# A change to a kernel

A Trainium2 kernel in raw Bass. Each change is traced through the code before it is run; then its result is given, and at the end why.

## The inputs

From the reference program:

~~~python
kernel_name = 'mk_macaron_d2_jaxref_r8_4e11c7'
~~~

The reference program's inputs, by name, type and shape:

~~~text
L0_attn_hidden_states: float32 [1, 1024, 512]
L0_attn_w_qkv: float32 [768, 512]
L0_attn_b_qkv: float32 [768]
L0_attn_w_dense: float32 [512, 512]
L0_attn_b_dense: float32 [512]
L0_ffn_gate_w: float32 [16, 512]
L0_ffn_bias: float32 [16]
L0_ffn_Wg: float32 [16, 256, 512]
L0_ffn_Wu: float32 [16, 256, 512]
L0_ffn_Wd: float32 [16, 512, 256]
L0_ffn_Sg: float32 [256, 512]
L0_ffn_Su: float32 [256, 512]
L0_ffn_Sd: float32 [512, 256]
L1_attn_Wqkv: float32 [512, 384]
L1_attn_bqkv: float32 [384]
L1_attn_Wo: float32 [128, 512]
L1_attn_bo: float32 [512]
L1_ffn_up: float32 [16, 32, 128]
L1_ffn_down: float32 [16, 128, 32]
L1_ffn_perm: int32 [512]
~~~

## The kernel

This version passes the check below. Parts that the changes do not touch are left out, as marked.

~~~python
from contextlib import ExitStack
import concourse.bass as bass
from concourse import mybir
ALU = mybir.AluOpType
ACT = mybir.ActivationFunctionType
AX = mybir.AxisListType
F32 = mybir.dt.float32
F32R = mybir.dt.float32r
BF16 = mybir.dt.bfloat16
I32 = mybir.dt.int32
U32 = mybir.dt.uint32
P = 128
S = 1024
H = 512
T = S // P
KT = H // P
CH = 512
NCH = S // CH
EPS = 1e-5
E = 16
TOPK = 4
# ... lines 22 to 25 left out
W_COLS = GU_COLS + IT * H
RING = 8
AHEAD = 6
IN_XN = 3
OUTS = 4
NB = (S * TOPK + E * (P - 1)) // P
RAW = 5
# ... lines 33 to 35 left out
ROW = H + E
HEADS, KV, HD = 32, 8, 16
QPK = HEADS // KV
WQ = (HEADS + 2 * KV) * HD
ROUTE_COLS = 2 * T - 1 + TOPK + E
# ... lines 41 to 58 left out
    def load_x(self, eng, rows, second=False):
# ... lines 60 to 131 left out
    def __init__(self, sem, name="norm", turned_only=False):
# ... lines 133 to 167 left out
def moe_layer(m, name):
# ... lines 169 to 171 left out
    with ExitStack() as ctx:
        def sb(what, shape, dt=F32):
            return ctx.enter_context(nc.sbuf_tensor(f"{name}_{what}", shape, dt))
        def sem(what):
            return m.semaphore(f"{name}_{what}")
# ... lines 177 to 196 left out
        def load_raw(eng, slot, e):
            at = slot * W_COLS
            eng.dma_start(raw[:, at:at + GU_COLS], m.dram["w_gu"][e]).then_inc(raw_in[slot], 16)
            eng.dma_start(raw[:, at + GU_COLS:at + W_COLS], m.dram["w_down"][e]).then_inc(raw_in[slot], 16)
        with ExitStack() as part:
            def sb(what, shape, dt=F32):
                return part.enter_context(nc.sbuf_tensor(f"{name}_{what}", shape, dt))
            def pb(what, shape, dt=F32):
                return part.enter_context(nc.psum_tensor(f"{name}_{what}", shape, dt))
# ... lines 206 to 214 left out
            consts = sb("consts", [P, ROUTE_COLS])
# ... lines 216 to 227 left out
            before = sb("before", [P, P], BF16)
# ... lines 229 to 240 left out
            at, n_place, n_block = T * E * E, T * TOPK * P, T * TOPK * NB
# ... lines 242 to 268 left out
            POOL_TILES = 3
# ... lines 270 to 430 left out
            def _(dve):
# ... lines 432 to 444 left out
                row = index_row[:, :]
# ... lines 446 to 517 left out
                def mark_places():
                    dve.wait_ge(within_done, 1)
                    rest = T - POOL_TILES
# ... lines 521 to 572 left out
def routed_blocks(m, name, sem, xn_rows, acc_rows, raw, raw_in, load_raw, down_w,
                  silu, z, zt_hi, zt_lo, token_of, expert_of, raw_at, first_of, gathered, rows_out):
    nc = m.nc
    with ExitStack() as ctx:
        def sb(what, shape, dt=F32):
            return ctx.enter_context(nc.sbuf_tensor(f"{name}_{what}", shape, dt))
        def pb(what, shape, dt=F32):
            return ctx.enter_context(nc.psum_tensor(f"{name}_{what}", shape, dt))
        out_rows = [m.xn[:, s, :] for s in range(OUTS)]
        xn_half = m.xn[:, OUTS:T, :].rearrange("p t h -> p (t h)")
        rows = [xn_half[:, s * ROW:(s + 1) * ROW] for s in range(IN_XN)] + m.in_spare
# ... lines 584 to 682 left out
        def _(pe):
            def step(b, c):
                s = c % 2
                if there(b):
                    at = pe.value_load(raw_at[0:1, bass.ds(b, 1)], min_val=0, max_val=(RAW - 1) * W_COLS)
# ... lines 688 to 727 left out
        def _(act):
            def step(b, c):
                s = c % 2
                if there(b + 1):
                    expert = act.value_load(expert_of[0:1, bass.ds(b + 1, 1)], min_val=1, max_val=E)
                    at = act.value_load(raw_at[0:1, bass.ds(b + 1, 1)], min_val=0, max_val=(RAW - 1) * W_COLS)
# ... lines 734 to 755 left out
                if there(b + 2):
# ... lines 757 to 759 left out
                    ks, tokens = halves(s)
# ... lines 761 to 776 left out
        def _(dve):
            def step(b, c):
# ... lines 779 to 781 left out
                if there(b + 1):
                    at = dve.value_load(raw_at[0:1, bass.ds(b + 1, 1)], min_val=0, max_val=(RAW - 1) * W_COLS)
# ... lines 784 to 795 left out
                if there(b + 2):
                    ks, tokens = halves(s)
# ... lines 798 to 824 left out
def butterfly_layer(m, name, out):
    nc = m.nc
    HEADS, DH, M = 16, 32, 128
    QH = P // DH
    TC = CH // P
    with ExitStack() as ctx:
        def sb(what, shape, dt=F32):
            return ctx.enter_context(nc.sbuf_tensor(f"{name}_{what}", shape, dt))
        def pb(what, shape, dt=F32):
            return ctx.enter_context(nc.psum_tensor(f"{name}_{what}", shape, dt))
        def sem(what):
            return m.semaphore(f"{name}_{what}")
# ... lines 837 to 851 left out
        UNITS = NCH * KT
# ... lines 853 to 879 left out
        def _(pe):
# ... lines 881 to 908 left out
            for u in range(UNITS + 1):
# ... lines 910 to 912 left out
                if u < UNITS:
                    c, j = divmod(u, KT)
                    pe.wait_ge(io_read, u + 1)
                    for r in range(QH):
                        if u >= 1 and r % 2 == 0:
                            pe.wait_ge(gelu_done, 2 * u - 1 + r // 2)
                        rows = slice(DH * r, DH * (r + 1))
# ... lines 920 to 935 left out
        def _(act):
            for t in range(T):
                hi_tile(m, act, nm, dn[t % 2], t)
                if out is None and t == TC:
                    act.wait_ge(m.early_in, FULL_IN)
                    nc.scalar.copy(m.full.w_hi[:, :, :], w_raw[:, :, :]).then_inc(m.early_half, 1)
                    nc.scalar.copy(m.full.wo_hi[:, :], wo_raw[:, :]).then_inc(m.early_half, 1)
            for u in range(UNITS + 1):
# ... lines 944 to 949 left out
                if u >= 1:
                    c, j = divmod(u - 1, KT)
                    act.wait_ge(dn_done, u)
                    nc.scalar.copy(d_hi[:, j, c * CH:(c + 1) * CH], dn[(u - 1) % 2][:, :]).then_inc(d_hi_done, 1)
        @block.vector
        def _(dve):
# ... lines 956 to 973 left out
            for u in range(UNITS + 1):
# ... lines 975 to 977 left out
                if u >= 1:
                    c, j = divmod(u - 1, KT)
                    dve.wait_ge(d_hi_done, u)
                    nc.vector.tensor_tensor(d_lo[:, j, c * CH:(c + 1) * CH], dn[(u - 1) % 2][:, :],
                                            d_hi[:, j, c * CH:(c + 1) * CH].bitcast(F32), ALU.subtract).then_inc(d_lo_done, 1)
# ... lines 983 to 986 left out
def full_attention_layer(m, name):
# ... lines 988 to 990 left out
    with ExitStack() as ctx:
        def sb(what, shape, dt=F32):
            return ctx.enter_context(nc.sbuf_tensor(f"{name}_{what}", shape, dt))
        def pb(what, shape, dt=F32):
            return ctx.enter_context(nc.psum_tensor(f"{name}_{what}", shape, dt))
        def sem(what):
            return m.semaphore(f"{name}_{what}")
# ... lines 998 to 1009 left out
        sc = [pb(f"sc{s}", [P, S]) for s in range(2)]
# ... lines 1011 to 1018 left out
        sc_done, top_done, bias_done, prob_done = sem("sc_done"), sem("top_done"), sem("bias_done"), sem("prob_done")
        pt_done, low_keys, high_keys = sem("pt_done"), sem("low_keys"), sem("high_keys")
        inv_done = sem("inv_done")
        TC = CH // P
        PROJ = 3 * NCH
        Q, K, V = range(3)
        PAIR = 2 * P
# ... lines 1026 to 1029 left out
        READ = [(a == V, sum((b == V) == (a == V) for b, _ in UNIT[:u + 1])) for u, (a, _) in enumerate(UNIT)]
# ... lines 1031 to 1042 left out
        def _(pe):
            def project(u):
# ... lines 1045 to 1048 left out
                if u >= 2:
                    before, number = READ[u - 2]
                    pe.wait_ge(vt_read if before else qk_read, number)
# ... lines 1052 to 1061 left out
            def scores(t):
                if t >= 2:
                    pe.wait_ge(prob_done, t - 1)
                rows = slice(t * P, (t + 1) * P)
# ... lines 1066 to 1069 left out
                last.then_inc(sc_done, 1)
# ... lines 1071 to 1078 left out
            def attend(h):
                pe.wait_ge(low_keys, 2 * h + 2)
                pe.wait_ge(high_keys, 2 * h + 2)
                at = h * PAIR % CH
# ... lines 1083 to 1086 left out
            def output(t):
# ... lines 1088 to 1093 left out
                rows = slice(t * P, (t + 1) * P)
                product(nc, out_bank(t), [(o_hi[:, rows], o_lo[:, rows], wo_hi[:, :], wo_lo[:, :])]).then_inc(y_done, 1)
# ... lines 1096 to 1116 left out
        def _(act):
# ... lines 1118 to 1142 left out
            def upper(c):
                act.wait_ge(attended, (c + 1) * CH // PAIR)
                nc.scalar.copy(o_hi[:, c * CH:(c + 1) * CH], pj[c][:, :]).then_inc(o_hi_done, 1)
            act.wait_ge(vt_done, 1)
            nc.scalar.copy(v[:, 0:CH], pt[:, 0:CH]).then_inc(v_done, 1)
# ... lines 1148 to 1156 left out
        def _(dve):
            def lower_half(u):
# ... lines 1159 to 1163 left out
                nc.vector.scalar_tensor_tensor(out=qk_lo[a][:, cols], in0=pj[u % 2][:, :], scalar=b_qkv[:, a:a + 1],
                                               in1=qk_hi[a][:, cols].bitcast(F32), op0=ALU.add, op1=ALU.subtract).then_inc(qk_read, 1)
# ... lines 1166 to 1172 left out
            def maximum(t):
                dve.wait_ge(sc_done, t + 1)
                nc.vector.tensor_reduce(top[:, t:t + 1], sc[t % 2][:, :], AX.X, ALU.max).then_inc(top_done, 1)
# ... lines 1176 to 1181 left out
            def lower(c):
                dve.wait_ge(o_hi_done, c + 1)
                cols = slice(c * CH, (c + 1) * CH)
                nc.vector.tensor_tensor(o_lo[:, cols], pj[c][:, :], o_hi[:, cols].bitcast(F32), ALU.subtract).then_inc(o_read, 1)
# ... lines 1186 to 1198 left out
            for t in range(T):
# ... lines 1200 to 1202 left out
                next_moments(m, dve, x_done, t + 1, t)
                if t == 1:
                    lower(1)
# ... lines 1206 to 1227 stand in the diff
                return ctx.enter_context(nc.sbuf_tensor(f"{name}_{what}", shape, dt))
            def pb(what, shape, dt=F32):
                return ctx.enter_context(nc.psum_tensor(f"{name}_{what}", shape, dt))
# ... lines 1231 to 1235 left out
            swap = sb("swap", [P, P], F32R)
            q_hi = [sb(f"q_hi{s}", [P, CH], F32R) for s in range(2)]
            q_lo = [sb(f"q_lo{s}", [P, CH], F32R) for s in range(2)]
# ... lines 1239 to 1247 stand in the diff
            rot = [pb(f"rot{s}", [P, CH]) for s in range(2)]
            nm = NormSems(sem, turned_only=m.have_stats)
            c_in, swap_done, v_init = sem("c_in"), sem("swap_done"), sem("v_init")
# ... lines 1251 to 1258 stand in the diff
            UNITS = FEATS * NCH
            TURN = [n for n in range(UNITS) if n % FEATS < FEATS - 1]
            number = {n: r for r, n in enumerate(TURN)}
            KEYS = [r for r, n in enumerate(TURN) if n % FEATS == 0]
# ... lines 1263 to 1265 left out
            with nc.Block() as block:
                @block.sync
                def _(sp):
                    sp.dma_start(b_qkv[:, :], m.dram["b_qkv"]).then_inc(c_in, 16)
                    sp.dma_start(cos[:, :], m.dram["cos"]).then_inc(c_in, 16)
                    sp.dma_start(sin[:, :], m.dram["sin"]).then_inc(c_in, 16)
                    m.clear_stale(sp)
# ... lines 1273 to 1286 stand in the diff
                def _(pool):
                    rstd_gpsimd(m, pool, nm)
                    for n in range(UNITS + 3):
                        if n - 1 in number:
# ... lines 1291 to 1306 stand in the diff
                        c, j = divmod(n, FEATS)
                        if n == 0:
# ... lines 1309 to 1311 left out
                        if n - 2 in number:
                            pe.wait_ge(cos_done, number[n - 2] + 1)
                        elif n >= 2:
                            pe.wait_ge(v_read, v_units(n - 2))
                        cols = slice(c * CH, (c + 1) * CH)
                        feats = slice(j * P, (j + 1) * P)
                        product(nc, pj[n % 2][:, :], [(w_hi[:, k, feats], w_lo[:, k, feats], m.xt_hi[:, k, cols],
                                                       m.xt_lo[:, k, cols]) for k in range(KT)]).then_inc(pj_done, 1)
                    def rotate(n):
                        r = number[n]
# ... lines 1322 to 1336 left out
                    for n in range(2, UNITS + 1):
                        if n < UNITS:
                            unit(n)
                        if n - 1 in number:
                            rotate(n - 1)
                    pe.wait_ge(v_read, NCH)
                    for t in range(T):
                        last = nc.tensor.transpose(xp[t * P // CH][:, t * P % CH:t * P % CH + P],
                                                   vt[:, t * P:(t + 1) * P], m.ident[:, :])
                    last.then_inc(vt_done, 1)
                @block.scalar
                def _(act):
                    def read(n):
                        c, j = divmod(n, FEATS)
                        act.wait_ge(pj_done, n + 1)
                        if n in number:
                            r = number[n]
# ... lines 1354 to 1358 left out
                            nc.scalar.activation(vt[:, c * CH:(c + 1) * CH], pj[n % 2][:, :], ACT.Identity,
                                                 bias=b_qkv[:, j:j + 1]).then_inc(v_read, 1)
# ... lines 1361 to 1371 stand in the diff
                            hi_tile(m, act, nm, xp[(HALF_T + 1) % 2], HALF_T + 1)
                            hi_tile(m, act, nm, xp[(HALF_T + 2) % 2], HALF_T + 2)
                        if n == 1:
                            hi_tile(m, act, nm, xp[(HALF_T + 3) % 2], HALF_T + 3)
                        if n - 2 in number:
                            r = number[n - 2]
# ... lines 1378 to 1388 stand in the diff
                        dve.wait_ge(nm.summed, t + 1)
                        nc.vector.bn_stats(out=m.stats[:, t, :], in_=m.x[:, t, :]).then_inc(nm.stats, 1)
# ... lines 1391 to 1393 left out
                    def normal(t):
                        dve.wait_ge(nm.rstd, t + 1)
                        nc.vector.tensor_scalar(m.xn[:, t, :], m.x[:, t, :], m.mean_var[:, t, 0:1], m.rstd[:, t:t + 1],
                                                ALU.subtract, ALU.mult).then_inc(nm.xn, 1)
                    def lo(t):
                        lo_tile(m, dve, nm, xp[t % 2], t)
                    def straight(n):
                        c, j = divmod(n, FEATS)
                        r = number[n]
                        dve.wait_ge(hi_done, r + 1)
                        nc.vector.scalar_tensor_tensor(out=q_lo[r % 2][:, :], in0=pj[n % 2][:, :], scalar=b_qkv[:, j:j + 1],
                                                       in1=q_hi[r % 2][:, :].bitcast(F32), op0=ALU.add,
                                                       op1=ALU.subtract).then_inc(lo_done, 1)
                        if r >= 2:
                            dve.wait_ge(turned_done, r - 1)
                        nc.vector.scalar_tensor_tensor(out=with_cos[r % 2][:, :], in0=pj[n % 2][:, :], scalar=b_qkv[:, j:j + 1],
                                                       in1=cos[:, c * CH:(c + 1) * CH], op0=ALU.add, op1=ALU.mult).then_inc(cos_done, 1)
                    def crossed(n):
                        c = n // FEATS
                        r = number[n]
# ... lines 1414 to 1424 stand in the diff
                        stats(t)
                        moments(t)
# ... lines 1427 to 1436 left out
                    normal(T - 1)
                    lo(T - 2)
# ... lines 1439 to 1457 stand in the diff
                return ctx.enter_context(nc.sbuf_tensor(f"{name}_{what}", shape, dt))
            def pb(what, shape, dt=F32):
                return ctx.enter_context(nc.psum_tensor(f"{name}_{what}", shape, dt))
            wd_hi = outer.enter_context(nc.sbuf_tensor(f"{name}_wd_hi", [P, KT, H], F32R))
            wd_lo = outer.enter_context(nc.sbuf_tensor(f"{name}_wd_lo", [P, KT, H], F32R))
# ... lines 1463 to 1469 stand in the diff
            warm = sb("warm", [1, 1])
            top = sb("top", [P, T, QPK])
# ... lines 1472 to 1489 stand in the diff
            sc_done, exp_done, v_ready, pv_done = sem("sc_done"), sem("exp_done"), sem("v_ready"), sem("pv_done")
            masked, no_later_in = sem("masked"), sem("no_later_in")
            po_read, out_turn, inv_done, ctx_done = sem("po_read"), sem("out_turn"), sem("inv_done"), sem("ctx_done")
            MAX_UNITS = [(t, kc, h) for c in range(NCH) for t in range((c + 1) * TC - 1, c * TC - 1, -1)
                         for kc in range(c + 1) for h in range(QPK)]
            NMU = len(MAX_UNITS)
            HALF0 = sum(t < TC for t, _, _ in MAX_UNITS)
            STEPS = [(0, kb) for kb in range(TC)] + [(1, half * TC + kb) for kb in range(TC) for half in range(2)]
            NS = len(STEPS)
# ... lines 1499 to 1532 stand in the diff
                        base = gn * sum(NEG_OPS) + sum(NEG_OPS[:h])
                        k = 0
                        pool.wait_ge(mx_read, gn * NMU + (NMU if h else HALF0))
                        source = top[:, h * TC:(h + 1) * TC, :]
                        nc.gpsimd.tensor_scalar(neg[:, :, :], source, -1.0, None, ALU.mult).then_inc(neg_chain, 1)
                        k += 1
                        pool.wait_ge(neg_chain, base + k)
                        if some(gn * NCH + h - 1):
                            pool.wait_ge(neg_turn, gn * NCH + h - 1)
# ... lines 1542 to 1559 stand in the diff
                        pool.wait_ge(pv_done, g * NS + 1)
                        nc.gpsimd.tensor_copy(v_now[:, :, :], v_all[:, :, g:g + 1, :].rearrange(
                            "p t a d -> p t (a d)")).then_inc(v_ready, 1)
                    def mask(g, u):
                        c, kb = STEPS[u]
                        o = kb * P - c * CH
                        pool.wait_ge(exp_done, g * (NS * QPK) + ((u + 1) * QPK + BANKS))
                        nc.gpsimd.affine_select(prob[u % 2][:, :, o:o + P], prob[u % 2][:, :, o:o + P], [[0, QPK], [1, P]],
                                                ALU.is_ge, 0.0, base=0, channel_multiplier=-1).then_inc(masked, 1)
                    def prepare_dense(g):
                        if g == 0:
                            pool.wait_ge(dense_in, 32)
                        if g == KT // 2:
                            pool.wait_ge(dense_in, 48)
                        if g < KT:
                            raw = wd_raw[:, g % (KT // 2), :]
                            nc.gpsimd.tensor_copy(wd_hi[:, g, :], raw).then_inc(wd_half, 1)
                            pool.wait_ge(wd_half, g + 1)
                            nc.gpsimd.tensor_tensor(wd_lo[:, g, :], raw, wd_hi[:, g, :].bitcast(F32),
                                                    ALU.subtract).then_inc(wd_ready, 1)
                        nc.gpsimd.tensor_tensor(m.x[:, g, :], m.x[:, g, :], b_out[:, :], ALU.add).then_inc(x_biased, 1)
                    def group(g, first, more):
                        if not first:
                            split_maxima(g, 1)
                        values(g)
                        for u in range(NS):
                            if u in DIAGONAL:
                                mask(g, u)
                            if u == 1 and not first:
                                put_maxima(g, 1)
                            if u == C0 - 1 and more:
                                split_maxima(g + 1, 0)
                            if u == C0 + 2 and more:
# ... lines 1593 to 1599 stand in the diff
                    split_maxima(0, 1)
                    put_maxima(0, 1)
                    for g in range(KV):
                        group(g, g == 0, g < KV - 1)
                @block.tensor
                def _(pe):
                    def maximum(gn, i):
# ... lines 1607 to 1636 stand in the diff
                        if u in DIAGONAL:
                            pe.wait_ge(masked, g * len(DIAGONAL) + (DIAGONAL.index(u) + 1))
                        else:
                            pe.wait_ge(exp_done, g * (NS * QPK) + ((u + 1) * QPK + BANKS))
                        if u == 0:
                            pe.wait_ge(v_ready, g + 1)
                        if kb == 0:
                            pe.wait_ge(po_read, g * NCH + (c + 1))
                        o = max(0, kb * P - c * CH)
                        for h in range(QPK):
                            last = nc.tensor.matmul(po[2 * HD * h:2 * HD * (h + 1), o:CH], v_now[:, kb, :],
                                                    prob[u % 2][:, h, o:CH], start=(kb == 0), stop=(kb == (c + 1) * TC - 1))
                        last.then_inc(pv_done, 1)
                    def turn_output(g, c):
                        pe.wait_ge(po_read, g * NCH + (c + 2))
                        for u in range(TC):
                            last = nc.tensor.transpose(small_f[:, u * P:(u + 1) * P], out_t[:, u * P:(u + 1) * P], m.ident[:, :])
# ... lines 1654 to 1659 stand in the diff
                                scores(g, u, h)
                                if more:
                                    maximum(g + 1, UPS * u + h)
                                if h == 2 and u >= 1:
                                    values(g, u - 1)
                                elif h == 2 and not first:
                                    values(g - 1, NS - 1)
                            if u == 1 and not first:
                                pe.wait_ge(ctx_done, g * NCH)
                                turn_maxima(g, 1)
                            if u == 2 and not first:
                                pe.wait_ge(neg_read, g * NCH + 2)
                                turn_output(g - 1, 1)
                            if u == C0 + 1 and more:
                                pe.wait_ge(ctx_done, g * NCH + 1)
                                turn_maxima(g + 1, 0)
                            if u == C0 + 4:
                                if more:
                                    pe.wait_ge(neg_read, g * NCH + NCH + 1)
                                else:
                                    pe.wait_ge(ctx_done, g * NCH + 1)
# ... lines 1681 to 1697 stand in the diff
                @block.scalar
                def _(act):
                    def read_maxima(gn, h):
                        act.wait_ge(neg_turn, gn * NCH + h + 1)
                        if not isinstance(gn, int) or gn:
                            act.wait_ge(neg_in[h], gn * (16 * MROWS))
                        nc.scalar.copy(neg_turned[h][:, :], small[0:MROWS * QPK, 0:CH]).then_inc(neg_read, 1)
                    def read_output(g, c):
                        act.wait_ge(pv_done, g * NS + ((C0, NS)[c] + 1))
                        act.wait_ge(out_turn, g * NCH + (c + 1))
                        nc.scalar.copy(out_t[:, :], po[:, :]).then_inc(po_read, 1)
                    def group(g, first, more):
                        for u in range(NS):
                            c, kb = STEPS[u]
                            o = max(0, kb * P - c * CH)
                            if some(g * NS + u):
                                act.wait_ge(pv_done, g * NS + u)
                            for h in range(QPK):
                                act.wait_ge(sc_done, g * (NS * QPK) + (u * QPK + h + 1))
                                nc.scalar.activation(prob[u % 2][:, h, o:CH], sc[(u * QPK + h) % BANKS][:, o:CH], ACT.Exp,
                                                     scale=SCALE).then_inc(exp_done, 1)
                                if u == 2 and h == 0 and not first:
                                    read_maxima(g, 1)
                            if u == 0 and not first:
                                read_output(g - 1, 1)
                            if u == C0:
# ... lines 1724 to 1731 stand in the diff
                    group(0, True, True)
                    with act.Fori(1, KV - 1) as g:
                        group(g, False, True)
                    group(KV - 1, False, False)
                    read_output(KV - 1, 1)
                @block.vector
                def _(dve):
                    def maximum(gn, i):
                        t, kc, h = MAX_UNITS[i]
                        w = min(CH, (t + 1) * P - kc * CH)
                        if i == 0 and some(gn):
                            dve.wait_ge(neg_done, gn * NCH - 1)
                        if i == HALF0 and some(gn):
                            dve.wait_ge(neg_done, gn * NCH)
                        dve.wait_ge(mx_done, gn * NMU + (i + 1))
                        found = mx[i % BANKS][:, 0:w]
                        if t * P >= (kc + 1) * CH:
                            nc.vector.tensor_reduce(top_low[:, t - TC, h:h + 1], found, AX.X, ALU.max).then_inc(mx_read, 1)
                            return
                        if kc:
                            dve.wait_ge(mx_read, gn * NMU + (i - QPK + 1))
                        least = top_low[:, t - TC, h:h + 1] if kc else LEAST
                        nc.vector.tensor_tensor_reduce(found, found, no_later[:, CH - w:CH], 1.0, least, ALU.add, ALU.max,
                                                       top[:, t, h:h + 1]).then_inc(mx_read, 1)
                    def normalise(g, c):
                        dve.wait_ge(out_turn, g * NCH + (c + 2))
                        o = small_f.rearrange("p (t h d) -> p t h d", t=TC, h=QPK)
                        nc.vector.reciprocal(inv[:, :, :], o[:, :, :, HD]).then_inc(inv_done, 1)
                        dve.wait_ge(inv_done, g * NCH + c + 1)
                        nc.vector.tensor_tensor(m.xn[:, c * TC:(c + 1) * TC, bass.ds(g * (QPK * HD), QPK * HD)].rearrange(
                            "p t (h d) -> p t h d", h=QPK), o[:, :, :, 0:HD],
                            inv[:, :, :].unsqueeze(3).broadcast_to([P, TC, QPK, HD]), ALU.mult).then_inc(ctx_done, 1)
                    def group(g, first, more):
                        for u in range(NS):
                            if more:
                                for i in range(UPS):
                                    maximum(g + 1, UPS * u + i)
                            if u == 3 and not first:
                                normalise(g - 1, 1)
                            if u == C0 + 5:
                                normalise(g, 0)
# ... lines 1773 to 1780 left out
        with ExitStack() as ctx:
            def sb(what, shape, dt=F32):
                return ctx.enter_context(nc.sbuf_tensor(f"{name}_{what}", shape, dt))
            def pb(what, shape, dt=F32):
                return ctx.enter_context(nc.psum_tensor(f"{name}_{what}", shape, dt))
# ... lines 1786 to 1789 left out
            with nc.Block() as block:
                @block.tensor
                def _(pe):
                    pe.wait_ge(wd_ready, KT)
                    for t in range(T + 1):
                        if t < T:
                            transpose_tile(m, pe, cm, xp[t % 2], t, ready=False)
                        if t >= 1:
# ... lines 1798 to 1800 left out
                            rows = slice((t - 1) * P, t * P)
# ... lines 1802 to 1839 left out
def program(nc, m_in, out, stages):
# ... lines 1841 to 1846 left out
    m.dram = m_in
    layers = {"moe": moe_layer, "causal": causal_attention_layer, "full": full_attention_layer}
    with ExitStack() as ctx:
        def sb(what, shape, dt=F32):
            return ctx.enter_context(nc.sbuf_tensor(what, shape, dt))
# ... lines 1852 to 1855 left out
        m.ident = sb("ident", [P, P])
# ... lines 1857 to 1870 left out
        with nc.Block() as block:
# ... lines 1872 to 1876 left out
            def _(sp):
                sp.dma_start(m.ident[:, :], m.dram["identity"]).then_inc(ident_in, 16)
                m.load_x(sp, m.dram["hidden"])
# ... lines 1880 to 1882 left out
        early = ExitStack()
        for n, stage in enumerate(stages):
            if stage == "moe" and stages[n + 1] == "causal":
# ... lines 1886 to 1892 stand in the diff
                m.tables = ButterflyTables(sb)
            if stage == "butter" and stages[n + 1:n + 2] == ("full",):
                m.full = FullWeights(sb)
# ... lines 1896 to 1903 stand in the diff
            m.have_stats = stage != "moe"
            if m.have_stats:
                m.carried += T
STAGES = ("moe", "causal", "moe", "butter", "full", "butter")
# ... lines 1908 to 1979 left out
~~~

## The check

Each version is built for the chip and then run in the instruction-level simulator with its race detector on. The run must end, and the outputs must be finite and agree with the reference within bounds. A version can fail by a data race, a semaphore race, a deadlock, NaN or inf, wrong values, a read of memory that it has not written, or a refusal by the build. The simulator fills memory that was never written with NaN and refuses most reads of bytes that still belong to an earlier tile. The race detector takes semaphore waits and drains, with what follows from them, as order. Queue order serves between TensorE's matmuls and transposes, except in the row-tile case below; on another engine it does not order a compute instruction's write after an earlier compute instruction's read, whatever the distance. It also counts as data races, when nothing orders them, two engines on one PSUM bank and 32-partition quadrant, reads included; two matmuls from different row tiles of one tiling mode into one bank and quadrant; and two Pool instructions in which different Q7 cores both read or both write the same 16 partitions, the cores being counted from each operand's start partition. A wait on an engine's compute instruction covers its earlier compute instructions. Most reads of SBUF or PSUM bytes last written under another tensor's name are refused, padding included.

## Change 1, to the kernel above

~~~diff
--- before.py
+++ after.py
@@ -1206,22 +1206,32 @@
                 if t >= 1:
                     next_normal(m, dve, t - 1)
             next_normal(m, dve, T - 1)
-def causal_attention_layer(m, name, split):
+def causal_attention_layer(m, name):
     nc = m.nc
     HD, KV, QPK = 16, 8, 4
     HEADS = KV * QPK
     SCALE = 1.0 / HD
     QK_ROWS = (KV + HEADS) * HD
-    Q_PART = (0, 0, 1, 0, 1, 2)
-    K_PART = (0, 1, 0, 2, 1, 0)
-    STACK = len(Q_PART) * HD
-    MROWS = 3
+    Q_PART = (0, 0, 1)
+    K_PART = (0, 1, 0)
+    MROWS = 2
+    MAX_AT = 2 * HD
+    SCORE_ROWS = slice(0, 3 * HD + MROWS)
+    MAXIMA_ROWS = slice(64, 64 + 3 * HD)
+    IN_SCORES = (0, HD, 2 * HD + MROWS)
+    IN_MAXIMA = (64, 64 + HD, 64 + 2 * HD)
     with ExitStack() as outer:
         def sem(what):
             return m.semaphore(f"{name}_{what}")
-        parts_dram = nc.dram_tensor(f"{name}_parts", [3, QK_ROWS, S], BF16, kind="Internal").ap()
-        v_all, ks, ident = m.v_all, m.ks, m.ident_half
-        consts, stack_in, ones_done = sem("consts"), sem("stack_in"), sem("ones_done")
+        parts_dram = nc.dram_tensor(f"{name}_parts", [2, QK_ROWS, S], F32, kind="Internal").ap()
+        v_all = m.v_all
+        ks = outer.enter_context(nc.sbuf_tensor(f"{name}_keys", [P, 2 * 2 * S], BF16))[:, :]
+        for_scores_in, for_maxima_in, ones_done = sem("for_scores_in"), sem("for_maxima_in"), sem("ones_done")
+        def load_keys(eng, rows, g, done):
+            at = g % 2 * S
+            for a, row in enumerate(rows):
+                eng.dma_start(ks.bitcast(F32)[row:row + HD, at:at + S],
+                              parts_dram[K_PART[a], g * HD:(g + 1) * HD, :]).then_inc(done, 16)
         dense_in, wd_half, wd_ready, x_biased = sem("dense_in"), sem("wd_half"), sem("wd_ready"), sem("x_biased")
         with ExitStack() as ctx:
             def sb(what, shape, dt=F32):
@@ -1239,9 +1249,8 @@
             with_cos = [sb(f"with_cos{s}", [P, CH]) for s in range(2)]
             with_sin = [sb(f"with_sin{s}", [P, CH]) for s in range(2)]
             turned = [sb(f"turned{s}", [P, CH]) for s in range(2)]
-            rest = [sb(f"rest{s}", [P, CH]) for s in range(2)]
             NPB = 4
-            part = [sb(f"part{s}", [P, 3, CH], BF16) for s in range(NPB)]
+            part = [sb(f"part{s}", [P, 2, CH], F32R) for s in range(NPB)]
             vt = sb("vt", [P, S])
             xp = [pb(f"xp{s}", [P, CH]) for s in range(2)]
             pj = [pb(f"pj{s}", [P, CH]) for s in range(2)]
@@ -1251,8 +1260,7 @@
             swap_in = sem("swap_in")
             pj_done, hi_done, lo_done, cos_done, rot_done, sin_done = (
                 sem("pj_done"), sem("hi_done"), sem("lo_done"), sem("cos_done"), sem("rot_done"), sem("sin_done"))
-            turned_done, p1_done, rest_done, p2_done, p3_done = (
-                sem("turned_done"), sem("p1_done"), sem("rest_done"), sem("p2_done"), sem("p3_done"))
+            turned_done, part_hi_done, part_lo_done = sem("turned_done"), sem("part_hi_done"), sem("part_lo_done")
             v_read, vt_done, v_done = sem("v_read"), sem("vt_done"), sem("v_done")
             part_out = [sem(f"part_out{s}") for s in range(NPB)]
             FEATS = WQ // P
@@ -1273,14 +1281,14 @@
                     for r, n in enumerate(TURN):
                         c, j = divmod(n, FEATS)
                         row = j * P
-                        sp.wait_ge(p3_done, r + 1)
+                        sp.wait_ge(part_lo_done, r + 1)
                         sp.dma_start(parts_dram[:, row:row + P, c * CH:(c + 1) * CH].rearrange("a p s -> p a s"),
-                                     part[r % NPB][:, :, :]).then_inc(part_out[r % NPB], 16)
+                                     part[r % NPB][:, :, :].bitcast(F32)).then_inc(part_out[r % NPB], 16)
                         if r == KEYS[-1] + 1:
                             for k in KEYS:
                                 sp.wait_ge(part_out[k % NPB], 16 * (k // NPB + 1))
-                            for a in range(len(Q_PART)):
-                                sp.dma_start(ks[a * HD:(a + 1) * HD, 0:S], parts_dram[K_PART[a], 0:HD, :]).then_inc(stack_in, 16)
+                            load_keys(sp, IN_MAXIMA, 0, for_maxima_in)
+                            load_keys(sp, IN_SCORES, 0, for_scores_in)
                     for s in range(NPB):
                         sp.wait_ge(part_out[s], 16 * len(range(s, len(TURN), NPB)))
                 @block.gpsimd
@@ -1291,16 +1299,14 @@
                             r = number[n - 1]
                             pool.wait_ge(sin_done, r + 1)
                             if r >= 2:
-                                pool.wait_ge(rest_done, r - 1)
+                                pool.wait_ge(part_lo_done, r - 1)
                             nc.gpsimd.tensor_tensor(turned[r % 2][:, :], with_cos[r % 2][:, :], with_sin[r % 2][:, :],
                                                     ALU.add).then_inc(turned_done, 1)
                         if n - 2 in number:
                             r = number[n - 2]
-                            pool.wait_ge(p1_done, r + 1)
-                            if r >= 2:
-                                pool.wait_ge(p3_done, r - 1)
-                            nc.gpsimd.tensor_tensor(rest[r % 2][:, :], turned[r % 2][:, :], part[r % NPB][:, 0, :],
-                                                    ALU.subtract).then_inc(rest_done, 1)
+                            pool.wait_ge(part_hi_done, r + 1)
+                            nc.gpsimd.tensor_tensor(part[r % NPB][:, 1, :], turned[r % 2][:, :], part[r % NPB][:, 0, :].bitcast(F32),
+                                                    ALU.subtract).then_inc(part_lo_done, 1)
                 @block.tensor
                 def _(pe):
                     def unit(n):
@@ -1361,11 +1367,10 @@
                     act.dma_start(swap_raw[:, :], m.dram["swap"]).then_inc(swap_in, 16)
                     act.wait_ge(swap_in, 16)
                     nc.scalar.copy(swap[:, :], swap_raw[:, :]).then_inc(swap_done, 1)
-                    nc.scalar.copy(ident[:, :], m.ident[:, :]).then_inc(consts, 1)
                     for t in range(HALF_T + 1):
                         hi_tile(m, act, nm, xp[t % 2], t)
                     act.wait_ge(c_in, 48)
-                    for n in range(UNITS + 4):
+                    for n in range(UNITS + 2):
                         if n < UNITS:
                             read(n)
                         if n == 0:
@@ -1378,11 +1383,7 @@
                             act.wait_ge(turned_done, r + 1)
                             if r >= NPB:
                                 act.wait_ge(part_out[r % NPB], 16 * (r // NPB))
-                            nc.scalar.copy(part[r % NPB][:, 0, :], turned[r % 2][:, :]).then_inc(p1_done, 1)
-                        if n - 3 in number:
-                            r = number[n - 3]
-                            act.wait_ge(rest_done, r + 1)
-                            nc.scalar.copy(part[r % NPB][:, 1, :], rest[r % 2][:, :]).then_inc(p2_done, 1)
+                            nc.scalar.copy(part[r % NPB][:, 0, :], turned[r % 2][:, :]).then_inc(part_hi_done, 1)
                 @block.vector
                 def _(dve):
                     def stats(t):
@@ -1414,11 +1415,6 @@
                         dve.wait_ge(rot_done, r + 1)
                         nc.vector.tensor_tensor(with_sin[r % 2][:, :], rot[r % 2][:, :], sin[:, c * CH:(c + 1) * CH],
                                                 ALU.mult).then_inc(sin_done, 1)
-                    def third(n):
-                        r = number[n]
-                        dve.wait_ge(p2_done, r + 1)
-                        nc.vector.tensor_tensor(part[r % NPB][:, 2, :], rest[r % 2][:, :], part[r % NPB][:, 1, :],
-                                                ALU.subtract).then_inc(p3_done, 1)
                     nc.vector.memset(v_all[:, :, :, HD + 1:2 * HD], 0.0).then_inc(v_init, 1)
                     nc.vector.memset(v_all[:, :, :, HD:HD + 1], 1.0).then_inc(v_init, 1)
                     for t in range(T - 1):
@@ -1439,19 +1435,16 @@
                     straight(1)
                     crossed(0)
                     lo(T - 1)
-                    for n in range(2, UNITS + 4):
+                    for n in range(2, UNITS + 1):
                         if n in number:
                             straight(n)
                         if n - 1 in number:
                             crossed(n - 1)
-                        if n - 3 in number:
-                            third(n - 3)
                     dve.wait_ge(vt_done, 1)
                     dve.wait_ge(v_init, 2)
                     for c in range(NCH):
                         nc.vector.tensor_copy(v_all[:, c * (CH // P):(c + 1) * (CH // P), :, 0:HD],
                                               xp[c][:, :].rearrange("p (t g d) -> p t g d", t=CH // P, g=KV)).then_inc(v_done, 1)
-        split.close()
         m.qkv_hi = m.qkv_lo = None
         with ExitStack() as ctx:
             def sb(what, shape, dt=F32):
@@ -1463,7 +1456,7 @@
             BANKS = 3
             QG = QPK * S
             TC = CH // P
-            qs = sb("qs", [P, HEADS * S], BF16)
+            qs = sb("qs", [P, 2 * 2 * QG], BF16)
             v_now = sb("v_now", [P, T, 2 * HD])
             wd_raw = sb("wd_raw", [P, KT // 2, H])
             b_out = sb("b_out", [P, H])
@@ -1472,18 +1465,16 @@
             top_low = sb("top_low", [P, TC, QPK])
             no_later = sb("no_later", [P, CH])
             neg = sb("neg", [P, TC, QPK])
-            left = sb("left", [P, TC, QPK])
-            neg_parts = [sb(f"neg_parts{h}", [P, TC, MROWS, QPK], BF16) for h in range(NCH)]
-            neg_turned = [sb(f"neg_turned{h}", [MROWS * QPK, CH], BF16) for h in range(NCH)]
+            neg_parts = [sb(f"neg_parts{h}", [P, TC, MROWS, QPK], F32R) for h in range(NCH)]
+            neg_turned = [sb(f"neg_turned{h}", [MROWS * QPK, CH]) for h in range(NCH)]
             prob = [sb(f"prob{s}", [P, QPK, CH]) for s in range(2)]
             out_t = sb("out_t", [P, CH])
             inv = sb("inv", [P, TC, QPK])
             sc = [pb(f"sc{s}", [P, CH]) for s in range(BANKS)]
             mx = [pb(f"mx{s}", [P, CH]) for s in range(BANKS)]
             po = pb("po", [P, CH])
-            small = pb("small", [P, 2 * CH], BF16)
-            small_f = small[:, :].bitcast(F32)
-            first_q_in = sem("first_q_in")
+            small = pb("small", [P, CH])
+            small_f = small[:, :]
             mx_done, mx_read, neg_chain, neg_done, neg_turn, neg_read = (
                 sem("mx_done"), sem("mx_read"), sem("neg_chain"), sem("neg_done"), sem("neg_turn"), sem("neg_read"))
             neg_in = [m.gpsimd_dma_semaphore(f"neg_in{h}", KV * MROWS * 16)[0] for h in range(NCH)]
@@ -1499,34 +1490,39 @@
             UPS = NMU // NS
             C0 = TC
             LEAST = -3e38
-            NEG_OPS = (4, 4)
+            NEG_OPS = (2, 2)
             DIAGONAL = [u for u, (c, kb) in enumerate(STEPS) if kb >= c * TC]
             LOADS = 2 * len(Q_PART)
-            def first_queries(eng, a):
-                eng.dma_start(qs[a * HD:(a + 1) * HD, 0:QG].rearrange("d (h s) -> d h s", h=QPK),
-                              parts_dram[Q_PART[a], KV * HD:KV * HD + QPK * HD, :].rearrange(
-                                  "(h d) s -> d h s", h=QPK)).then_inc(first_q_in, 16)
+            q_f, q_r, k_r = qs[:, :].bitcast(F32), qs[:, :].bitcast(F32R), ks.bitcast(F32R)
+            def load_queries(eng, rows, g, a, done):
+                at = g % 2 * QG
+                eng.dma_start(q_f[rows[a]:rows[a] + HD, at:at + QG].rearrange("d (h s) -> d h s", h=QPK),
+                              parts_dram[Q_PART[a], KV * HD + g * QPK * HD:KV * HD + (g + 1) * QPK * HD, :].rearrange(
+                                  "(h d) s -> d h s", h=QPK)).then_inc(done, 16)
             with nc.Block() as block:
                 @block.sync
                 def _(sp):
-                    def load(g):
+                    def load(rows, g, done):
+                        sp.wait_ge(done, 16 * LOADS * g)
+                        load_keys(sp, rows, g, done)
                         for a in range(len(Q_PART)):
-                            rows = slice(a * HD, (a + 1) * HD)
-                            sp.dma_start(ks[rows, bass.ds(g * S, S)],
-                                         parts_dram[K_PART[a], bass.ds(g * HD, HD), :]).then_inc(stack_in, 16)
-                            sp.dma_start(qs[rows, bass.ds(g * QG, QG)].rearrange("d (h s) -> d h s", h=QPK),
-                                         parts_dram[Q_PART[a], bass.ds(g * (QPK * HD) + KV * HD, QPK * HD), :].rearrange(
-                                             "(h d) s -> d h s", h=QPK)).then_inc(stack_in, 16)
-                    for a in range(0, len(Q_PART), 2):
-                        first_queries(sp, a)
+                            load_queries(sp, rows, g, a, done)
+                    for a in (0, 2):
+                        load_queries(sp, IN_MAXIMA, 0, a, for_maxima_in)
                     sp.dma_start(no_later[:, :], m.dram["later"]).then_inc(no_later_in, 16)
                     sp.dma_start(wd_raw[:, :, :], m.dram["w_dense"][:, 0:KT // 2, :]).then_inc(dense_in, 16)
                     sp.dma_start(b_out[:, :], m.dram["b_dense"].rearrange("(a h) -> a h", a=1).broadcast_to([P, H])).then_inc(dense_in, 16)
-                    with sp.Fori(1, KV) as g:
-                        sp.wait_ge(stack_in, g * (16 * LOADS) - 16 * LOADS // 2)
-                        load(g)
-                    sp.wait_ge(wd_ready, KT // 2)
-                    sp.dma_start(wd_raw[:, :, :], m.dram["w_dense"][:, KT // 2:KT, :]).then_inc(dense_in, 16)
+                    load(IN_MAXIMA, 1, for_maxima_in)
+                    for g in range(KV - 1):
+                        if g:
+                            sp.wait_ge(sc_done, g * NS * QPK)
+                        load(IN_SCORES, g + 1, for_scores_in)
+                        if g == KT // 2:
+                            sp.wait_ge(wd_ready, KT // 2)
+                            sp.dma_start(wd_raw[:, :, :], m.dram["w_dense"][:, KT // 2:KT, :]).then_inc(dense_in, 16)
+                        if g + 2 < KV:
+                            sp.wait_ge(mx_done, (g + 1) * NMU)
+                            load(IN_MAXIMA, g + 2, for_maxima_in)
                 @block.gpsimd
                 def _(pool):
                     def split_maxima(gn, h):
@@ -1542,18 +1538,12 @@
                         nc.gpsimd.tensor_copy(neg_parts[h][:, :, 0, :], neg[:, :, :]).then_inc(neg_chain, 1)
                         k += 1
                         pool.wait_ge(neg_chain, base + k)
-                        nc.gpsimd.tensor_tensor(left[:, :, :], neg[:, :, :], neg_parts[h][:, :, 0, :], ALU.subtract).then_inc(neg_chain, 1)
-                        k += 1
-                        pool.wait_ge(neg_chain, base + k)
-                        nc.gpsimd.tensor_copy(neg_parts[h][:, :, 1, :], left[:, :, :]).then_inc(neg_chain, 1)
-                        k += 1
-                        pool.wait_ge(neg_chain, base + k)
-                        nc.gpsimd.tensor_tensor(neg_parts[h][:, :, 2, :], left[:, :, :], neg_parts[h][:, :, 1, :],
+                        nc.gpsimd.tensor_tensor(neg_parts[h][:, :, 1, :], neg[:, :, :], neg_parts[h][:, :, 0, :].bitcast(F32),
                                                 ALU.subtract).then_inc(neg_done, 1)
                     def put_maxima(gn, h):
                         pool.wait_ge(neg_read, gn * NCH + h + 1)
                         for a in range(MROWS):
-                            pool.dma_start(qs[STACK + a:STACK + a + 1, gn * QG:(gn + 1) * QG].rearrange(
+                            pool.dma_start(q_f[MAX_AT + a:MAX_AT + a + 1, gn % 2 * QG:(gn % 2 + 1) * QG].rearrange(
                                 "a (h s) -> a h s", h=QPK)[:, :, h * CH:(h + 1) * CH],
                                 neg_turned[h][a * QPK:(a + 1) * QPK, :]).then_inc(neg_in[h], 16)
                     def values(g):
@@ -1593,7 +1583,7 @@
                                 put_maxima(g + 1, 0)
                             if u == C0 + 3:
                                 prepare_dense(g)
-                    nc.gpsimd.memset(ks[STACK:STACK + MROWS, :], 1.0).then_inc(ones_done, 1)
+                    nc.gpsimd.memset(ks.bitcast(F32)[MAX_AT:MAX_AT + MROWS, :], 1.0).then_inc(ones_done, 1)
                     pool.wait_ge(ones_done, 1)
                     split_maxima(0, 0)
                     put_maxima(0, 0)
@@ -1607,30 +1597,30 @@
                         t, kc, h = MAX_UNITS[i]
                         mu = gn * NMU + i
                         if i == 0:
-                            pe.wait_ge(stack_in, gn * (16 * LOADS) + 16 * LOADS // 2)
-                            if isinstance(gn, int):
-                                pe.wait_ge(first_q_in, 16 * LOADS // 2)
+                            pe.wait_ge(for_maxima_in, (gn + 1) * 16 * LOADS)
                         if some(mu - (BANKS - 1)):
                             pe.wait_ge(mx_read, mu - (BANKS - 1))
                         w = min(CH, (t + 1) * P - kc * CH)
-                        at = gn * QG + (h * S + t * P)
-                        nc.tensor.matmul(mx[i % BANKS][:, 0:w], qs[0:STACK, bass.ds(at, P)],
-                                         ks[0:STACK, bass.ds(gn * S + kc * CH, w)], start=True, stop=True).then_inc(mx_done, 1)
+                        at = gn % 2 * QG + h * S + t * P
+                        key = gn % 2 * S + kc * CH
+                        nc.tensor.matmul(mx[i % BANKS][:, 0:w], q_r[MAXIMA_ROWS, at:at + P], k_r[MAXIMA_ROWS, key:key + w],
+                                         start=True, stop=True).then_inc(mx_done, 1)
                     def turn_maxima(gn, h):
                         pe.wait_ge(neg_done, gn * NCH + h + 1)
                         if not isinstance(gn, int) or gn * NCH + h >= 1:
                             pe.wait_ge(neg_read, gn * NCH + h)
                         for u in range(TC):
                             last = nc.tensor.transpose(small[0:MROWS * QPK, u * P:(u + 1) * P],
-                                                       neg_parts[h][:, u, :, :].rearrange("p a h -> p (a h)"), ident[:, :])
+                                                       neg_parts[h][:, u, :, :].rearrange("p a h -> p (a h)").bitcast(F32), m.ident[:, :])
                         last.then_inc(neg_turn, 1)
                     def scores(g, u, h):
                         c, kb = STEPS[u]
                         pe.wait_ge(exp_done, g * (NS * QPK) + (u * QPK + h + 1))
                         o = max(0, kb * P - c * CH)
                         b = (u * QPK + h) % BANKS
-                        nc.tensor.matmul(sc[b][:, o:CH], ks[0:STACK + MROWS, bass.ds(g * S + kb * P, P)],
-                                         qs[0:STACK + MROWS, bass.ds(g * QG + (h * S + c * CH + o), CH - o)],
+                        key = g % 2 * S + kb * P
+                        at = g % 2 * QG + h * S + c * CH
+                        nc.tensor.matmul(sc[b][:, o:CH], k_r[SCORE_ROWS, key:key + P], q_r[SCORE_ROWS, at + o:at + CH],
                                          start=True, stop=True).then_inc(sc_done, 1)
                     def values(g, u):
                         c, kb = STEPS[u]
@@ -1654,6 +1644,8 @@
                         last.then_inc(out_turn, 1)
                     def group(g, first, more):
                         for u in range(NS):
+                            if u == 0:
+                                pe.wait_ge(for_scores_in, (g + 1) * 16 * LOADS)
                             if u == 0 or u == C0:
                                 pe.wait_ge(neg_in[STEPS[u][0]], g * (16 * MROWS) + 16 * MROWS)
                             for h in range(QPK):
@@ -1681,17 +1673,14 @@
                                 turn_output(g, 0)
                     pe.sem_inc(pv_done, 1)
                     pe.sem_inc(out_turn, 1)
-                    pe.wait_ge(consts, 1)
                     for i in range(NMU):
                         maximum(0, i)
                         if i == HALF0 + 1:
                             turn_maxima(0, 0)
                     turn_maxima(0, 1)
                     pe.wait_ge(ones_done, 1)
-                    group(0, True, True)
-                    with pe.Fori(1, KV - 1) as g:
-                        group(g, False, True)
-                    group(KV - 1, False, False)
+                    for g in range(KV):
+                        group(g, g == 0, g < KV - 1)
                     values(KV - 1, NS - 1)
                     pe.wait_ge(ctx_done, KV * NCH)
                     turn_output(KV - 1, 1)
@@ -1724,8 +1713,9 @@
                                 read_output(g, 0)
                             if u == C0 + 2 and more:
                                 read_maxima(g + 1, 0)
-                    for a in range(1, len(Q_PART), 2):
-                        first_queries(act, a)
+                    load_queries(act, IN_MAXIMA, 0, 1, for_maxima_in)
+                    for a in range(len(Q_PART)):
+                        load_queries(act, IN_SCORES, 0, a, for_scores_in)
                     nc.scalar.activation(warm[:, :], m.ident[0:1, 0:1], ACT.Exp).then_inc(exp_done, BANKS)
                     for h in range(NCH):
                         read_maxima(0, h)
@@ -1886,7 +1876,6 @@
                 m.v_all = early.enter_context(nc.sbuf_tensor("v_all", [P, T, KV, 2 * HD], F32))
                 m.ks = early.enter_context(nc.sbuf_tensor("ks", [P, KV * S], BF16))
                 m.w_qkv = m.ks[:, 0:2 * KT * WQ].bitcast(F32).rearrange("p (k w) -> p k w", k=KT)
-                m.ident_half = early.enter_context(nc.sbuf_tensor("ident_half", [P, P], BF16))
                 split = ExitStack()
                 m.qkv_hi, m.qkv_lo = (split.enter_context(nc.sbuf_tensor(f"qkv_{half}{n}", [P, KT, WQ], F32R)) for half in ("hi", "lo"))
             if stage == "moe" and stages[n + 1] == "butter":
@@ -1896,8 +1885,9 @@
             if stage == "butter":
                 butterfly_layer(m, f"{stage}{n}", out if n == len(stages) - 1 else None)
             else:
-                layers[stage](m, f"{stage}{n}", *([split] if stage == "causal" else []))
+                layers[stage](m, f"{stage}{n}")
             if stage == "causal":
+                split.close()
                 early.close()
                 m.w_qkv = None
             m.release()
~~~

### Trace

1. The hunks, in order:
   - Signature and constants: parts go from three BF16 to two F32. MROWS is 2, with scores on rows 0:50 and maxima on rows 64:112. A new `keys` tensor, `load_keys` and two load semaphores appear.
   - `rest` goes; `part` becomes `[P, 2, CH]` F32R; `part_hi_done` and `part_lo_done` replace five semaphores.
   - Sync: stores `part` and loads group 0 keys.
   - Pool: the low part is written directly.
   - Act and DVE: the ident copy, second part and third part go, and the loops shorten.
   - `split.close()` moves to `program`.
   - `qs` becomes two F32 slots; `left` goes; `neg_parts`, `neg_turned` and `small` widen.
   - Sync loads, split/put of maxima, the ones memset, PE operands and waits, Act first loads.
   - `ident_half` goes.

2. Constants. FEATS = 768/128 = 6, UNITS = 12, TURN = 0..4 and 6..10, so r = 0..9 and KEYS = [0, 5]. NMU = (4·1 + 4·2)·4 = 48, NS = 12, UPS = 4, LOADS = 6, so one group of loads adds 96.

3. Can Pool overwrite `turned` too early? For r = 2 Pool waits `part_lo_done` ≥ 1, the low part of r = 0. That subtraction itself waited `part_hi_done` ≥ 1, so Act's read of the slot is covered as well. At r = 5 (n = 6) it needs 4, the low part of r = 3, issued at iteration 5. At r = 9 (iteration 11) it needs 8, r = 7, issued at iteration 10. Neither a race nor a cycle.

4. Reuse of `part` slots: at r = 4 Act waits `part_out[0]` ≥ 16 before writing the high half. Pool's low half waits on Act's `part_hi_done`, so it inherits that wait. The store waits `part_lo_done` ≥ r+1, which covers both halves. Act ends at n = 13 and needs only n−2 = 10; DVE ends at n = 12, past `crossed(10)`. No unit is dropped.

5. Group 0 keys: at r = 6 sync waits `part_out[0]` ≥ 16 and `part_out[1]` ≥ 32. Could r = 4's store fill slot 0's first 16? It is issued only after Act saw 16 for r = 0, so no. Both halves of the key rows are in DRAM before `load_keys`. Queries are loaded in the next block, after the trailing waits on all of `part_out`.

6. Who writes each operand byte? Score keys land on rows 0:16, 16:32 and 34:50; the memset `ks.bitcast(F32)[MAX_AT:MAX_AT + MROWS, :]` fills 32:34 over both slots. Queries land on the same rows, with 32:34 from `put_maxima`. Maxima rows 64:80, 80:96 and 96:112 are all loaded. `SCORE_ROWS` is 0:50 and `MAXIMA_ROWS` 64:112, with no gap. The new `keys` tensor has its own name, so old `w_qkv` bytes are not read through it.

7. Load counts. Maxima of group 0: three key DMAs, sync's a = 0 and 2, Act's a = 1, total 96. Scores: three keys and Act's three, total 96. PE waits `(gn + 1) * 16 * LOADS` and `(g + 1) * 16 * LOADS`. Can group 1 fill group 0's wait? `load` first waits `16 * LOADS * g`, 96 for g = 1, so no mixture meets it. The last group reaches 768 on each.

8. Slot reuse by loads. Maxima of group 2 go to slot 0 after `mx_done` ≥ 48, all of group 0. Scores of group 2 go to slot 0 at sync's g = 1, after `sc_done` ≥ 48, all scores of group 0. At g = 6, scores 7 enter slot 1 after `sc_done` ≥ 288, groups 0..5. Each wait covers the last reader.

9. Deadlock? PE's group g needs scores g, loaded at sync's g−1, which waits for scores of groups below g−1. Its maxima(g+1) come from that same trip, which waits `mx_done` ≥ g·48, maxima through g−1, issued by PE by group g−2. No cycle. The dense reload comes at sync's g = 2 with `wd_ready` ≥ 2, given by Pool's groups 0 and 1; Pool's group 2 then waits `dense_in` 48. Sync reaches it after scores of groups 0 and 1, so it also ends.

10. `put_maxima` now overwrites a live slot: for gn = 2, h = 0 it writes slot 0, last read by scores of group 0. It waits `neg_read` ≥ 5. Act's copy waits `neg_turn` ≥ 5, raised by PE's `turn_maxima(2, 0)` in group 1, behind every score of group 0. For h = 1 the same chain runs with 6. The WAR closes.

11. The Pool chain: `NEG_OPS = (2, 2)` matches the scaling and the copy. The last subtraction now reads `neg` and raises only `neg_done`. Can the next split overwrite `neg` before that read ends? Every split is followed by `put_maxima` before the next split. That waits `neg_read`, which follows `neg_turn`, which follows PE's wait on `neg_done`. The read is covered. `neg_parts[h]` still waits `gn * NCH + h - 1` turns, its previous use.

12. Operand types. `neg_parts...bitcast(F32)`, F32 `m.ident` and F32 `small` agree; four transposes fill 512 columns, 2 KiB, one bank. `neg_turned` rows a·4+h match the put. All load DMAs are F32 to F32, so the cast rule of the Trainium skill's DMA page is not touched. Memset starts at partition 32, the maxima matmul at 64, both quadrant starts. Maxima use the lower row tile, but they write only `mx`, scores only `sc`: no shared bank.

13. `q_r` and `k_r` are read as F32R although DMAs and the memset wrote the bytes as F32. The values are already rounded, since `part` and `neg_parts` were written F32R, and 1.0 is exact. Whether the builder demands an F32R writer is not settled by the printed lines; the Trainium skill does not say.

14. Values: Q_PART (0,0,1) against K_PART (0,1,0) gives hi·hi + hi·lo + lo·hi, the usual product here. Two negated-maximum rows times 1.0 carry hi and lo. The maximum cancels in softmax as both numerator and the ones column share it.

15. Space in the attention scope: keys +8192, retained `qkv` halves +24576, `qs` −32768, `neg_parts` +64, `neg_turned` +2048, `left` −64, `ident_half` −256; net +1792 bytes. The projection scope grows by keys 8192, `part` 4096, less `rest` 4096 and 256. The full total rests on left-out lines. `split` is closed before `early`, in nesting order.

16. Removed waits: `consts` guarded only `ident_half`, now unused; `first_q_in` is folded into `for_maxima_in`. Act's Fori still sees the same counts of `sc_done` and `neg_turn` from the unrolled PE loop.

17. No fault is met in the printed lines. The riskiest new access is `put_maxima` into a two-slot `qs`, closed by `pool.wait_ge(neg_read, gn * NCH + h + 1)` through PE's turn. The remaining doubt is a build refusal, over F32R reads of F32-written bytes or space. The forecast is a pass.

Verdict before the run: it passes the check (chance of passing: 66 in 100).

### Result

The version passed the check. It also gave the right result on a Trainium2 chip.

## Why change 1 passed

A near version deadlocked:

~~~text
DeadlockException: Deadlock detected!
simulate(): machine quiescent with 48 timeline(s) still parked — deadlock:
  core 0 I-10005: parked on SemWait { wait: SyncWait { sync_type: semaphore, id: 238, ant_name: Some("causal1_sc_done"), wait_mode: sem_ge_reg, wait_value: None, wait_reg: Some("Activation_tmp_10002") }, receive_overhead_ns: 8 }
  core 0 I-10613: parked on SemWait { wait: SyncWait { sync_type: semaphore, id: 230, ant_name: Some("causal1_mx_done"), wait_mode: sem_ge_imm, wait_value: Some(188), wait_reg: None }, receive_overhead_ns: 7 }
[cut]
~~~

From that version to this one:

~~~diff
--- before.py
+++ after.py
@@ -1518,9 +1518,10 @@
                             sp.wait_ge(sc_done, g * NS * QPK)
                         load(IN_SCORES, g + 1, for_scores_in)
+                        if g == KT // 2:
+                            sp.wait_ge(wd_ready, KT // 2)
+                            sp.dma_start(wd_raw[:, :, :], m.dram["w_dense"][:, KT // 2:KT, :]).then_inc(dense_in, 16)
                         if g + 2 < KV:
                             sp.wait_ge(mx_done, (g + 1) * NMU)
                             load(IN_MAXIMA, g + 2, for_maxima_in)
-                    sp.wait_ge(wd_ready, KT // 2)
-                    sp.dma_start(wd_raw[:, :, :], m.dram["w_dense"][:, KT // 2:KT, :]).then_inc(dense_in, 16)
                 @block.gpsimd
                 def _(pool):
~~~

The easiest break is the in-order sync queue, which now mixes slot-guarded loads with the dense reload. In group 2 Pool runs `prepare_dense`, which stops at `pool.wait_ge(dense_in, 48)`. The reload that raises `dense_in` to 48 now stands in sync's trip `if g == KT // 2:`. Sync gets there after `sc_done` 96 and needs `wd_ready` 2, both supplied by groups 0 and 1.

The near version put the reload after the loop. Sync's trip 3 then waits `sc_done` for 3·48 = 144, all of groups 0 to 2. Pool, held at u = 7 of group 2, never reaches `mask(2, 9)`, so PE stops in `values(2, 9)`, at u = 10, h = 2. PE has then issued 96 + 43 = 139 scores and 144 + 43 = 187 maxima.

The message agrees: I-10613 waits `mx_done` at 188, the count DVE needs for the next maximum. I-10005 is Act's register wait on `sc_done`, by the code likely 140. The rest is cut, so the Pool and sync waits are read from the code.

The rule comes from the code: a load must not stand behind a wait that can be met only after its own consumer has received that load.

The trace in hindsight. The forecast was right. Step 9 decided it: it places the reload at sync's g = 2, counts `wd_ready` ≥ 2 from groups 0 and 1, and sees Pool's group 2 wait for 48. It did not show how a later reload would stall, and step 17 ranked `put_maxima` as the riskiest access instead. Step 1 miscounts: `part_hi_done` and `part_lo_done` replace four semaphores (`p1_done`, `rest_done`, `p2_done`, `p3_done`), not five, since `turned_done` stays. The build and pass settle step 13's doubt only for `q_r` and `k_r` here, whose bytes were written as F32 by these DMAs and the memset, and they settle step 15's doubt about space, which rested on left-out lines.

To carry over. When a whole-range preload becomes a two-slot load loop whose trips wait on consumer progress, check every other DMA on that queue: its consumer must not have to get past its own wait for that DMA before the queue can reach it.
